# A change to a kernel

A Trainium2 kernel in raw Bass. Each change is traced through the code before it is run; then its result is given, and at the end why.

## The inputs

From the reference program:

~~~python
kernel_name = 'mk_hybrid_d2_jaxref_r8_c460b9'
~~~

The reference program's inputs, by name, type and shape:

~~~text
L0_attn_a_x: float32 [1, 2048, 256]
L0_attn_a_Wq: float32 [256, 256]
L0_attn_a_Wk: float32 [256, 256]
L0_attn_a_Wv: float32 [256, 256]
L0_attn_a_Wo: float32 [256, 256]
L0_attn_b_Wq: float32 [256, 256]
L0_attn_b_Wk: float32 [256, 256]
L0_attn_b_Wv: float32 [256, 256]
L0_attn_b_Wo: float32 [256, 256]
L0_ffn_w_gate: float32 [1024, 256]
L0_ffn_w_up: float32 [1024, 256]
L0_ffn_w_down: float32 [256, 1024]
L1_attn_a_W_attn: float32 [256, 768]
L1_attn_a_W_proj: float32 [256, 256]
L1_attn_a_lambda_q1: float32 [256]
L1_attn_a_lambda_k1: float32 [256]
L1_attn_a_lambda_q2: float32 [256]
L1_attn_a_lambda_k2: float32 [256]
L1_attn_b_Wkv: float32 [256, 64]
L1_attn_b_Wkup: float32 [64, 256]
L1_attn_b_Wvup: float32 [64, 256]
L1_attn_b_Wq: float32 [256, 256]
L1_attn_b_Wqr: float32 [256, 64]
L1_attn_b_Wkr: float32 [64, 64]
L1_attn_b_Wo: float32 [256, 256]
L1_ffn_weight: float32 [256, 256]
L1_ffn_scale: float32 [256]
~~~

## The kernel

This version passes the check below. Parts that the changes do not touch are left out, as marked.

~~~python
from contextlib import ExitStack
import numpy as np
import concourse.bass as bass
from concourse import mybir
F32 = mybir.dt.float32
BF16 = mybir.dt.bfloat16
I32 = mybir.dt.int32
ALU = mybir.AluOpType
ACT = mybir.ActivationFunctionType
AX = mybir.AxisListType
P = 128
T, D, HID = 2048, 256, 1024
H, DH = 16, 16
NB = T // P
CH = 512
NC = T // CH
BPC = CH // P
KD = D // P
HG = 4
NG = H // HG
W1 = 1024
PARTS = 3
SROWS = 6 * DH
MROW = SROWS
KROWS = SROWS + PARTS
# ... lines 26 to 33 left out
LAG = 2
SETS = 3
RING2 = 3
class Count:
    def __init__(self, base=0):
        self.base, self.k = base, 0
    def next(self):
        self.k += 1
        return self.base + self.k
class Layer:
    def __init__(self, name, causal, zeros, rope, sem):
        self.name, self.causal, self.zeros, self.rope = name, causal, zeros, rope
        self.units = []
        self.chunk_last = []
        for c in range(NC):
            for sb in range(BPC * (c + 1) if causal else NB):
                self.units.append(("s", c, sb, max(0, sb - BPC * c) * P if causal else 0))
            if zeros:
# ... lines 52 to 63 stand in the diff
        self.masked = [u for u, x in enumerate(self.units) if x[0] == "m" or (x[0] == "s" and self.diagonal(u))]
# ... lines 65 to 81 stand in the diff
        self.slot_free = s("slot_free")
        self.neg_ready = s("neg_ready")
        self.score_ready = s("score_ready")
        self.exp_done = s("exp_done")
        self.mask_done = s("mask_done")
        self.pv_done = s("pv_done")
        self.out_saved = s("out_saved")
        self.v_ready = s("v_ready")
        self.suffix_ready = s("suffix_ready")
        self.chain = s("chain")
# ... lines 92 to 131 stand in the diff
    nc.disable_value_cache = True
    ctx = ExitStack()
    with ctx:
        def sb(name, shape, dt=F32):
            return ctx.enter_context(nc.sbuf_tensor(name, shape, dt))
        def sem(name):
            return ctx.enter_context(nc.semaphore(name))
        X = sb("X", [P, NB, D])
        HT = sb("HT", [P, NC, KD, CH])
        ON = HT[:].rearrange("p c k t -> p (c k t)").rearrange("p (b d) -> p b d", d=D)
        VALL = sb("VALL", [P, NB, D])
        VG = sb("VG", [P, NB, HG, 2 * DH])
        QF = sb("QF", [P, 2 * HG * T // 2])
        KF = sb("KF", [P, 2 * HG * T // 2])
        QS = QF[:].bitcast(BF16)
        KS = KF[:].bitcast(BF16)
        PF = sb("PF", [P, SETS * HG * CH])
        PT = PF[:].rearrange("p (u j t) -> p u j t", u=SETS, j=HG)
        WA = sb("WA", [P, 6144])
        WB = sb("WB", [P, 4096])
        WC = sb("WC", [P, 3072])
        MASKS = sb("MASKS", [P, 2, W1], BF16)
        JUNK = sb("JUNK", [P, W1], BF16)
        OS = sb("OS", [P, CH])
        IDF = sb("IDF", [P, P])
# ... lines 157 to 166 stand in the diff
        NW = sb("NW", [P, 8, BPC])
        LAM = sb("LAM", [P, 8])
        QSC = sb("QSC", [P, 1])
        SEL = sb("SEL", [P, 2])
        PS = ctx.enter_context(nc.psum_tensor("PS", [P, 8 * CH], F32))
        bank = lambda b, n=CH, o=0: PS[:, b * CH + o:b * CH + o + n]
        GT = QF[:, 0:4096].rearrange("p (m t) -> p m t", t=CH)
# ... lines 174 to 192 left out
        WAT = WB[:, 0:1536].rearrange("p (k n) -> p k n", k=KD)
# ... lines 194 to 203 left out
        RS = WA[:, 0:5120].bitcast(BF16).rearrange("p (i t) -> p i t", t=T)
        ROPE_Q, ROPE_K = (0, 1, 2), (3, 3, 4)
# ... lines 206 to 213 left out
        scr = {(L.name, w): nc.dram_tensor(f"parts_{L.name}_{w}", (PARTS, D, T), BF16, kind="Internal").ap()
# ... lines 215 to 217 left out
        x_ins = [x_in] + [sem(f"x_in{c}") for c in range(1, NC)]
# ... lines 219 to 248 left out
        PROJ = {"p0": (L0, W0, T ** -0.5), "p1": (L1, W1A, None), "p2": (L2, W2, (DH + ROPE) ** -0.5)}
# ... lines 250 to 254 left out
        for kind, steps in PROGRAM:
# ... lines 256 to 259 left out
            for i, (k, c) in enumerate(steps):
                steps[i] = (k, c, d_total, a_total)
                d_total += BANKS[k][0]
                a_total += BANKS[k][1]
                if pending:
                    a_total += KD
                    HT_AT.append(a_total)
# ... lines 267 to 275 stand in the diff
        @block.sync
        def _(sp):
            xv = a["x"].rearrange("o (b p) d -> p (o b) d", p=P)
            for c in range(NC):
                sp.dma_start(X[:, BPC * c:BPC * (c + 1), :], xv[:, BPC * c:BPC * (c + 1), :]).then_inc(x_ins[c], 16)
# ... lines 281 to 290 left out
            sp.dma_start(SEL[:], a["rows"]).then_inc(lam_in, 16)
            parts = Count()
            def parts_to_dram(dst, rows):
                n = parts.next() - 1
                sp.wait_ge(parts_ready, n + 1)
                sp.dma_start(dst, STG[0:rows, n % 2, :, :]).then_inc(parts_out[n % 2], 16)
            def project(kind, c):
                L = PROJ[kind][0]
                t = slice(c * CH, (c + 1) * CH)
                for w, e in PARTS_ORDER:
                    parts_to_dram(scr[L.name, w][:, e * P:(e + 1) * P, t].rearrange("i f t -> f i t"), P)
# ... lines 302 to 348 stand in the diff
                    if kind == "A":
                        sp.wait_ge(L0.pv_done, NG * L0.n_unit)
                        for dst, src in ((W2["q"], km(a["L1b_q"])), (W2["o"], km(a["L1b_o"])), (WN, km(a["hyp_w"])),
                                         (SCALE, a["hyp_scale"].partition_broadcast(P)),
                                         (WKV, km(a["kv"])), (WKUP, a["kup"]), (WVUP, a["vup"])):
                            sp.dma_start(dst, src).then_inc(w2_in, 16)
                        half = ROPE // 2
                        for i in range(2):
                            for h in range(2):
                                o = half * (h if i == 0 else 1 - h)
                                dst = slice(o, o + half)
                                src = slice(half * h, half * (h + 1))
                                sp.dma_start(WQR[i][:, :, dst], km(a["qr"])[:, :, src]).then_inc(w2_in, 16)
                                sp.dma_start(WKR[i][:, dst], a["kr"][:, src]).then_inc(w2_in, 16)
                    continue
                for k, c, d0, a0 in steps:
# ... lines 365 to 368 left out
                    if (k, c) == ("p2", 0):
                        sp.wait_ge(L1.pv_done, NG * L1.n_unit)
# ... lines 371 to 374 left out
                    if k == "hypout":
                        sp.wait_ge(x_done, c + 1)
                        ov = out.rearrange("o (b p) d -> p (o b) d", p=P)
                        sp.dma_start(ov[:, BPC * c:BPC * (c + 1), :], X[:, BPC * c:BPC * (c + 1), :]).then_inc(out_dma, 16)
            sp.wait_ge(out_dma, 16 * NC)
        @block.gpsimd
        def _(pool):
            g_ = nc.gpsimd
            order = Count()
            def link(ins):
                ins.then_inc(gp, 1)
                pool.wait_ge(gp, order.next())
            consts = Count()
            def constant(ins):
                ins.then_inc(const_ready, 1)
                pool.wait_ge(const_ready, consts.next())
            link(g_.memset(IDF[:], 0.0))
            link(g_.affine_select(out=IDF[:], in_=IDF[:], compare_op=ALU.not_equal, fill=1.0, base=0,
                                  pattern=[[-1, P]], channel_multiplier=1))
            constant(g_.tensor_copy(IDB[:], IDF[:]))
            link(g_.memset(MASKS[:, 0, :], 1.0))
            constant(g_.affine_select(out=MASKS[:, 0, W1 - P:W1], in_=MASKS[:, 0, W1 - P:W1], compare_op=ALU.is_ge, fill=0.0,
                                      base=0, pattern=[[-1, P]], channel_multiplier=1))
            constant(g_.tensor_scalar(MASKS[:, 1, :], MASKS[:, 0, :], -1.0, -LOWEST, ALU.add, ALU.mult))
            link(g_.memset(ONESEL[:], 0.0))
            constant(g_.memset(ONESEL[MROW:KROWS, :], 1.0))
# ... lines 401 to 407 stand in the diff
                n = parts.next() - 1
                pool.wait_ge(split_ready, n + 1)
                link(g_.tensor_copy(STG[0:rows, n % 2, 1, :], TA[0:rows, n % 2, :]))
                g_.tensor_tensor(STG[0:rows, n % 2, 2, :], TA[0:rows, n % 2, :], STG[0:rows, n % 2, 1, :], ALU.subtract)\
                    .then_inc(parts_ready, 1)
            def stage(L, g):
                chain = Count(g * (NB - 1))
                quarter = NB // 4
                for i in range(4):
                    b = slice(quarter * i, quarter * (i + 1))
# ... lines 418 to 449 stand in the diff
                    L = att[kind]
                    pool.wait_ge(a_free, A_COUNT[kind])
                    with pool.Fori(0, NG) as g:
                        stage(L, g)
                    continue
                for k, c, d0, a0 in steps:
                    if (k, c) == ("p1", 0):
                        pool.wait_ge(w1_in, 32)
                        half = D // 2
                        for n, w in enumerate(("q", "k")):
                            for i in range(2):
                                dst = W1A[w].rearrange("p k (h i d) -> p k h i d", i=2, d=DH // 2)[:, :, :, i, :]
                                o = (2 * i + n) * half
                                src = WAT[:, :, o:o + half].rearrange("p k (h d) -> p k h d", d=DH // 2)
                                for kk in range(KD):
                                    g_.tensor_copy(dst[:, kk], src[:, kk]).then_inc(perm_done, 1)
# ... lines 466 to 472 left out
        def _(pe):
            mm = nc.tensor.matmul
# ... lines 475 to 521 left out
            def main(k, c, d0, a0):
                ht = lambda kk: HT[:, c, kk, :]
                blk = lambda i: slice(i * P, (i + 1) * P)
                if k not in ("o0", "o1", "o2"):
                    pe.wait_ge(a_free, HT_AT[NC * (norms.k // NC - 1) + c])
                if k in ("p0", "p1"):
                    L, W, _ = PROJ[k]
# ... lines 529 to 536 left out
                if k == "p2":
                    L, W, _ = PROJ[k]
# ... lines 539 to 545 left out
                    for e in range(KD):
                        b = d_bank()
                        mm(bank(b), WKUP[:, e * P:(e + 1) * P], CKV[:, c % 2, :], start=True, stop=True).then_inc(d_ready, 1)
# ... lines 549 to 551 left out
                    for i in range(2):
                        b = d_bank()
                        mm(bank(b)[0:ROPE], WKR[i], CKV[:, c % 2, :], start=True, stop=True).then_inc(d_ready, 1)
# ... lines 555 to 563 left out
                if k == "ffn":
# ... lines 565 to 568 left out
                    for h in range(BPC // 2):
                        b = d_bank()
                        for i in range(2):
                            for m in range(HID // P):
                                if h == 0 and i == 0:
                                    pe.wait_ge(d_free, d0 + 2 * m + 2)
                                ins = mm(bank(b, D, i * D), GT[:, m, blk(2 * h + i)], WDT[:, m, :], start=m == 0, stop=m == HID // P - 1)
                        ins.then_inc(d_ready, 1)
                if k == "lin":
                    for e in range(KD):
                        for w in ("v", "k", "q"):
                            b, ready = (a_bank(), a_ready) if w == "v" else (d_bank(), d_ready)
                            over_k(bank(b), lambda kk: WL[w][:, kk, e * P:(e + 1) * P], ht).then_inc(ready, 1)
                    pe.wait_ge(d_free, d0 + 2 * KD)
# ... lines 583 to 644 stand in the diff
                        first, last = u == 0 or u - 1 in L.chunk_last, u in L.chunk_last
                        if first and c == 0:
                            pe.wait_ge(L.v_ready, group * 4 + 1)
                        if kind == "s" and sb_ % 4 == 0 and c == (sb_ // 4 if L.causal else 0):
                            pe.wait_ge(L.v_ready, group * 4 + (sb_ // 4 + 1))
                        if kind == "e" and c == 0:
                            pe.wait_ge(L.suffix_ready, (group + 1) * (NB - 1))
                        if first and c > 0:
                            pe.wait_ge(L.out_saved, group * NC + c)
                        if kind == "m" or L.diagonal(u):
                            pe.wait_ge(L.mask_done, group * L.n_mask + (L.mask_no[u] + HG))
                        else:
                            pe.wait_ge(L.exp_done, group * L.n_exp + (L.exp_no[u] + HG))
                        pieces = [(off, CH)] if kind == "s" else [(i * P, (i + 1) * P) for i in range(BPC)]
                        for i, (t0, t1) in enumerate(pieces):
                            for j in range(HG):
                                V = VG[:, sb_, j, :] if kind == "s" else (FG if kind == "e" else VG)[:, BPC * c + i, j, :]
                                ins = mm(PS[32 * j:32 * j + 2 * DH, 7 * CH + t0:7 * CH + t1], V, PT[:, u % SETS, j, t0:t1],
                                         start=first, stop=last, tile_position=(0, 32 * j), skip_group_check=True)
                        ins.then_inc(L.pv_done, 1)
            def attention(L):
                pe.wait_ge(d_free, D_COUNT[L_KEY[L.name]])
                pe.wait_ge(a_free, A_COUNT[L_KEY[L.name]])
# ... lines 668 to 680 stand in the diff
            norms = Count()
            for kind, steps in PROGRAM:
                if steps is None:
                    attention(att[kind])
                    continue
                pending = None
                if kind == "" and steps[0][0] == "o1":
# ... lines 688 to 697 left out
        def _(act):
# ... lines 699 to 701 left out
            def take(dst, src_of, scale=1.0, rows=P):
                n = na.next() - 1
                act.wait_ge(a_ready, n + 1)
                src = src_of(4 + n % 4)
# ... lines 706 to 708 left out
            def weight_copies():
                for w in (WGT, WUT):
                    for k in range(KD):
                        for m in range(2):
                            take(w[:, k, m * CH:(m + 1) * CH], bank).then_inc(a_free, 1)
# ... lines 714 to 717 left out
            def main(k, c, d0, a0):
# ... lines 719 to 729 left out
                if k in ("p0", "p1", "p2"):
                    for h in range(2):
                        b0 = BPC * c + 2 * h
                        take(VALL[:, b0:b0 + 2, :], lambda b: bank(b).rearrange("p (b d) -> p b d", d=D)).then_inc(a_free, 1)
# ... lines 734 to 751 left out
            for kind, steps in PROGRAM:
                if steps is None:
                    L = att[kind]
                    with act.Fori(0, NG) as g:
                        for u in L.exps:
                            for j in range(HG):
                                n = L.exp_no[u] + j
                                off = L.units[u][3]
                                act.wait_ge(L.score_ready, g * L.n_exp + (n + 1))
                                if j == 0 and u >= SETS:
                                    act.wait_ge(L.pv_done, g * L.n_unit + (u - SETS + 1))
                                if j == 0 and u >= SETS and L.units[u - SETS][0] == "e":
                                    act.wait_ge(L.mask_done, g * L.n_mask + (L.mask_no[u - SETS + 1] + HG))
                                sc.activation(PT[:, u % SETS, j, off:CH], bank(4 + n % RING2, CH - off), ACT.Exp).then_inc(L.exp_done, 1)
# ... lines 766 to 773 left out
        def _(dve):
            v = nc.vector
            order = Count()
            nd = Count()
            c_tanh, c_parts, c_n2 = Count(), Count(), Count()
            def link(*ins):
# ... lines 780 to 782 left out
                dve.wait_ge(vc, order.k)
# ... lines 784 to 807 left out
            def residual(c):
                for h in range(2):
                    b = bank_in()
                    x = X[:, BPC * c + 2 * h:BPC * c + 2 * h + 2, :]
                    ins = v.tensor_tensor(x, bank(b).rearrange("p (b d) -> p b d", d=D), x, ALU.add)
# ... lines 813 to 822 left out
            def main(k, c, d0, a0):
                if k in PROJ:
# ... lines 825 to 839 left out
                    if L.rope:
# ... lines 841 to 843 left out
                        for w in "qk":
                            s = float(scale) if w == "q" else 1.0
                            n = c_parts.next() - 1
                            for i, tab in enumerate((COS, SIN)):
                                b = bank_in()
                                v.scalar_tensor_tensor(out=RA[:, i, :], in0=bank(b)[0:ROPE], scalar=s, in1=tab[:, t],
                                                       op0=ALU.mult, op1=ALU.mult).then_inc(d_free, 1)
# ... lines 851 to 855 left out
                if k == "ffn":
                    for m in range(HID // P):
# ... lines 858 to 860 left out
                        v.scalar_tensor_tensor(out=TA[:, n % 2, :], in0=TH[:, n % 2, :], scalar=1.0, in1=bank(bg),
                                               op0=ALU.add, op1=ALU.mult).then_inc(d_free, 1)
                        dve.wait_ge(d_free, nd.k)
                        bu = bank_in()
                        v.scalar_tensor_tensor(out=GT[:, m, :], in0=TA[:, n % 2, :], scalar=0.5, in1=bank(bu),
                                               op0=ALU.mult, op1=ALU.mult).then_inc(d_free, 1)
                    residual(c)
                if k == "lin":
                    for e in range(KD):
# ... lines 870 to 872 left out
                        v.tensor_tensor(TA[:, n % 2, :], bank(b), VS[:, n % 2, :], ALU.mult).then_inc(d_free, 1)
# ... lines 874 to 880 left out
                        ins = v.scalar_tensor_tensor(out=VH[:, e, :], in0=bank(b), scalar=float(D) ** 0.5 / T, in1=CUM[:, c % 2, e, :],
# ... lines 882 to 886 left out
                if k in ("hyp", "hypout"):
                    if (k, c) == ("hyp", 0):
                        dve.wait_ge(w2_in, 16 * 15)
                    for h in range(2):
                        b = bank_in()
                        v.tensor_tensor(Y2[:, 2 * h:2 * h + 2, :], bank(b).rearrange("p (b d) -> p b d", d=D),
                                        SCALE.unsqueeze(1).to_broadcast([P, 2, D]), ALU.mult).then_inc(d_free, 1)
# ... lines 894 to 910 left out
                    for i in range(BPC):
                        x = X[:, BPC * c + i, :]
                        done.append(v.scalar_tensor_tensor(out=x, in0=Y2[:, i, :], scalar=NW[:, 7, i:i + 1], in1=x,
                                                           op0=ALU.mult, op1=ALU.add))
                    if k == "hypout":
                        done[-1].then_inc(x_done, 1)
# ... lines 917 to 939 stand in the diff
                                                         accum_out=dst)
                        else:
# ... lines 942 to 958 stand in the diff
                    if step[0] == "otr":
# ... lines 960 to 966 stand in the diff
                dve.wait_ge(lam_in, 16 * 5)
                link(*[v.tensor_tensor_reduce(out=JUNK[:, i * D:(i + 1) * D], in0=LV[:, 2 * i, :], in1=LV[:, 2 * i + 1, :], scale=1.0, scalar=0.0,
                                              op0=ALU.mult, op1=ALU.add, accum_out=LAM[:, i:i + 1]) for i in range(2)])
                v.tensor_copy(LAM[:, 4:6], LAM[:, 0:2]).then_inc(lam_dots, 1)
                dve.wait_ge(lam_exp, 1)
                link(v.tensor_tensor(LAM[:, 6:7], LAM[:, 2:3], LAM[:, 3:4], ALU.subtract))
                link(v.tensor_scalar(LAM[:, 6:7], LAM[:, 6:7], LAMBDA_INIT, -DIFF_SCALE, ALU.add, ALU.mult))
                link(v.tensor_scalar(LAM[:, 7:8], SEL[:, 0:1], DIFF_SCALE, None, ALU.mult))
                v.scalar_tensor_tensor(out=QSC[:], in0=SEL[:, 1:2], scalar=LAM[:, 6:7], in1=LAM[:, 7:8], op0=ALU.mult,
# ... lines 976 to 986 stand in the diff
                if steps is None:
                    attention(att[kind])
                    continue
                for k, c, d0, a0 in steps:
# ... lines 991 to 997 left out
_NAMES = {"x": "L0_attn_a_x", "L0a_q": "L0_attn_a_Wq", "L0a_k": "L0_attn_a_Wk", "L0a_v": "L0_attn_a_Wv", "L0a_o": "L0_attn_a_Wo",
# ... lines 999 to 1004 left out
def _shape_constants():
# ... lines 1006 to 1008 left out
    first = (np.arange(P) % DH < DH // 2).astype(np.float32)
    return {"cos": np.concatenate([cos, cos]), "sin": np.concatenate([-sin, sin]), "rows": np.stack([first, 1 - first], 1)}
def kernel(**inputs):
# ... lines 1012 to 1014 left out
    given = {k: np.ascontiguousarray(inputs[n]) for k, n in _NAMES.items()}
# ... lines 1016 to 1021 left out
~~~

## The check

Each version is built for the chip and then run in the instruction-level simulator with its race detector on. The run must end, and the outputs must be finite and agree with the reference within bounds. A version can fail by a data race, a semaphore race, a deadlock, NaN or inf, wrong values, a read of memory that it has not written, or a refusal by the build. The simulator fills memory that was never written with NaN and refuses most reads of bytes that still belong to an earlier tile. The race detector takes semaphore waits and drains, with what follows from them, as order. Queue order serves between TensorE's matmuls and transposes, except in the row-tile case below; on another engine it does not order a compute instruction's write after an earlier compute instruction's read, whatever the distance. It also counts as data races, when nothing orders them, two engines on one PSUM bank and 32-partition quadrant, reads included; two matmuls from different row tiles of one tiling mode into one bank and quadrant; and two Pool instructions in which different Q7 cores both read or both write the same 16 partitions, the cores being counted from each operand's start partition. A wait on an engine's compute instruction covers its earlier compute instructions. Most reads of SBUF or PSUM bytes last written under another tensor's name are refused, padding included.

## Change 1, to the kernel above

~~~diff
--- before.py
+++ after.py
@@ -52,12 +52,11 @@
                 self.units += [("e", c, None, 0), ("m", c, None, 0)]
             self.chunk_last.append(len(self.units) - 1)
         self.jobs = []
-        for j in range(HG):
-            for tb in range(NB):
-                end = (tb + 1) * P if causal else T
-                for i, s0 in enumerate(range(0, end, W1)):
-                    w = min(W1, end - s0)
-                    self.jobs.append((j, tb, i, s0, w, causal and s0 + w == end))
+        for tb in range(NB):
+            end = (tb + 1) * P if causal else T
+            for i, s0 in enumerate(range(0, end, W1)):
+                w = min(W1, end - s0)
+                self.jobs += [(j, tb, i, s0, w, causal and s0 + w == end) for j in range(HG)]
         self.exps = [u for u, x in enumerate(self.units) if x[0] != "m"]
         self.exp_no = {u: HG * n for n, u in enumerate(self.exps)}
         self.n_exp = HG * len(self.exps)
@@ -65,17 +64,16 @@
         self.mask_no = {u: HG * n for n, u in enumerate(self.masked)}
         self.n_mask = HG * len(self.masked)
         self.n_unit = len(self.units)
-        self.first = self.plan_first()
-        self.stage = self.plan(True)
-        self.last = self.plan(False)
-        ring = ("max", "mtr", "otr")
-        self.r_first = sum(s[0] in ring for s in self.first)
-        self.r_stage = sum(s[0] in ring for s in self.stage)
+        self.chunk_first = [0] + [u + 1 for u in self.chunk_last[:-1]]
+        self.plan()
+        ring = lambda steps: sum(s[0] in ("mtr", "otr") or (s[0] == "max" and s[2] == 0) for s in steps)
+        self.r_first, self.r_stage = ring(self.first), ring(self.stage)
         assert self.r_first % 2 == 0 and self.r_stage % 2 == 0
-        self.chain_first = CHAIN_NEG
-        self.chain_stage = CHAIN_NEG + NC * CHAIN_OUT
+        n_first = sum(s[0] == "neg" for s in self.first)
+        self.chain_first = n_first * CHAIN_NEG
+        self.chain_stage = NC * (CHAIN_NEG + CHAIN_OUT)
         s = lambda x: sem(f"{name}_{x}")
-        self.stack_in = [s(f"stack_in{j}") for j in range(HG)]
+        self.stack_in = s("stack_in")
         self.max_rows_in = s("max_rows_in")
         self.rope_in = s("rope_in")
         self.slot_ready = s("slot_ready")
@@ -92,40 +90,64 @@
     def diagonal(self, u):
         kind, c, sb, off = self.units[u]
         return self.causal and kind == "s" and sb >= BPC * c
-    def plan_first(self):
-        return [("max", n) for n in range(len(self.jobs))] + [("neg",), ("mtr", 0), ("mtr", 1)]
-    def plan(self, with_next):
-        n = self.n_unit
-        ahead = [("max", i) for i in range(len(self.jobs))] if with_next else []
-        total, steps, given = len(ahead), [], 0
-        late = []
-        cost = [0.25 * (CH - x[3]) / P if x[0] == "s" else 0.8 for x in self.units]
-        whole, run = sum(cost), 0.0
-        negged = not with_next
-        for u in range(n + LAG):
-            if u < n:
-                if self.units[u][0] != "m":
-                    steps.append(("score", u))
-                run += cost[u]
-            want = min(total, int(total * (run / whole - 0.04) / 0.86)) if u >= 2 else 0
-            while given < want:
-                steps.append(ahead[given])
-                given += 1
-            if given == total and not negged:
-                steps.append(("neg",))
-                late.append((u + 2, ("mtr", 0)))
-                late.append((u + 2, ("mtr", 1)))
-                negged = True
+    def plan(self):
+        width = lambda u: (CH - self.units[u][3]) / CH
+        rope = 4 if self.rope else 1
+        ones, chunk_end = [], {}
+        for n, (j, tb, i, s0, w, diag) in enumerate(self.jobs):
+            for x in range(0, w, CH):
+                ones.append((rope * min(CH, w - x) / CH, ("max", n, x // CH)))
+            if n + 1 == len(self.jobs) or self.jobs[n + 1][1] // BPC > tb // BPC:
+                c = tb // BPC
+                ones += [(0.5, ("neg", c)), (4.0, ("mtr", c))]
+                chunk_end[c] = sum(x[0] for x in ones)
+        total = sum(x[0] for x in ones)
+        twos = []
+        for u in range(self.n_unit + LAG):
+            if u < self.n_unit and self.units[u][0] != "m":
+                r = rope if self.units[u][0] == "s" else 1
+                twos += [(r * width(u), ("score", u, j)) for j in range(HG)]
             if u >= LAG:
-                steps.append(("pv", u - LAG))
-                if u - LAG in self.chunk_last:
-                    c = self.chunk_last.index(u - LAG)
+                k = u - LAG
+                twos.append((4.3 * width(k) if self.units[k][0] == "s" else 6.0, ("pv", k)))
+        whole = sum(x[0] for x in twos)
+        start, run = {}, 0.0
+        for cost, step in twos:
+            if step[0] == "score" and step[1] in self.chunk_first and step[2] == 0:
+                start[self.chunk_first.index(step[1])] = run / whole
+            run += cost
+        lead = max(chunk_end[c] - start[c] * total for c in range(NC)) + MARGIN * total
+        n_lead, run = 0, 0.0
+        while run < lead:
+            run += ones[n_lead][0]
+            n_lead += 1
+        slots = lambda k: sum(s[0] == "mtr" or (s[0] == "max" and s[2] == 0) for _, s in ones[:k])
+        while slots(n_lead) % 2 or (ones[n_lead][1][0] == "max" and ones[n_lead][1][2] > 0) or ones[n_lead][1][0] == "mtr":
+            n_lead += 1
+        self.first = [s + (0,) for _, s in ones[:n_lead]]
+        def merge(ahead):
+            steps, late, run, given, at = [], [], 0.0, 0.0, 0
+            for cost, step in twos:
+                while at < len(ahead) and (given < run / whole * total or late):
+                    if late and not (ahead[at][1][0] == "max" and ahead[at][1][2] > 0):
+                        break
+                    given += ahead[at][0]
+                    steps.append(ahead[at][1])
+                    at += 1
+                if late and late[0][0] <= run:
+                    steps.append(late.pop(0)[1])
+                steps.append(step)
+                run += cost
+                if step[0] == "pv" and step[1] in self.chunk_last:
+                    c = self.chunk_last.index(step[1])
                     steps.append(("save", c))
-                    late.append((u + 1, ("otr", c)))
-            for at, step in [x for x in late if x[0] <= u]:
-                steps.append(step)
-            late = [x for x in late if x[0] > u]
-        return steps + [x[1] for x in late]
+                    late.append((run + 6.0, ("otr", c)))
+            steps += [s for _, s in ahead[at:]]
+            return steps + [s for _, s in late]
+        rest = [(x, s + (0,)) for x, s in ones[n_lead:]]
+        self.stage = merge(rest + [(x, s + (1,)) for x, s in ones[:n_lead]])
+        self.last = merge(rest)
+MARGIN = 0.04
 CHAIN_NEG = 4
 CHAIN_OUT = 1
 def build(nc, a, out):
@@ -157,10 +179,10 @@
         IDB = sb("IDB", [P, P], BF16)
         ONE = sb("ONE", [P, 1])
         ONESEL = sb("ONESEL", [P, P], BF16)
-        MP = sb("MP", [P, 2, HG * NB])
-        MX = sb("MX", [P, 2, HG * NB])
-        NM = sb("NM", [P, 4, HG * NB], BF16)
-        MR = sb("MR", [P, 2, P], BF16)
+        MP = sb("MP", [P, 2, NC, HG * BPC])
+        MX = sb("MX", [P, 2, HG * BPC])
+        NM = sb("NM", [P, PARTS, HG * BPC], BF16)
+        MR = sb("MR", [P, P], BF16)
         RZ = sb("RZ", [P, BPC, HG])
         ST = sb("ST", [P, BPC, 6])
         MV = sb("MV", [P, BPC, 2])
@@ -267,9 +289,10 @@
                 pending = k in HAS_NORM
         L_KEY = {"a": "A", "b": "B", "c": "C"}
         block = ctx.enter_context(nc.Block())
-        STACK_DMAS = 16 * 9
+        STACK_DMAS = 16 * 12
+        ROW_DMAS = 16 * PARTS
         PARTS_ORDER = [("q", 0), ("q", 1), ("k", 0), ("k", 1)]
-        N_CONST = 9
+        N_CONST = 8
         passed = {n: sem(f"passed_{n}") for n in ("sp", "pool", "dve")}
         def settled(name, engine):
             engine.sem_inc(passed[name], 1)
@@ -302,47 +325,49 @@
                 if L.rope:
                     for w in "qk":
                         parts_to_dram(scr_r[w][:, :, t].rearrange("i f t -> f i t"), ROPE)
-            def load_head(L, j, row, slot):
-                q, k = scr[L.name, "q"], scr[L.name, "k"]
-                rows = lambda w, i, n=1: w[i:i + n, bass.ds(row, DH), :]
-                s = bass.ds(slot, T)
-                for n, i in enumerate((0, 0, 0, 1, 1, 2)):
-                    sp.dma_start(QS[n * DH:(n + 1) * DH, s], rows(q, i)).then_inc(L.stack_in[j], 16)
-                sp.dma_start(KS[0:3 * DH, s], rows(k, 0, 3)).then_inc(L.stack_in[j], 16)
-                sp.dma_start(KS[3 * DH:5 * DH, s], rows(k, 0, 2)).then_inc(L.stack_in[j], 16)
-                sp.dma_start(KS[5 * DH:6 * DH, s], rows(k, 0)).then_inc(L.stack_in[j], 16)
-            def max_rows(L, parity, ring_base):
-                sp.wait_ge(L.slot_free, ring_base)
+            def load_stacks(L, group, parity):
+                def rows(w, i):
+                    x = scr[L.name, w][i, bass.ds(group * (HG * DH), HG * DH), :]
+                    return x.rearrange("(j d) t -> d j t", d=DH)
+                for dst, w, order in ((QS, "q", (0, 0, 0, 1, 1, 2)), (KS, "k", (0, 1, 2, 0, 1, 0))):
+                    for n, i in enumerate(order):
+                        x = dst[n * DH:(n + 1) * DH, bass.ds(parity * (HG * T), HG * T)]
+                        sp.dma_start(x.rearrange("d (j t) -> d j t", j=HG), rows(w, i)).then_inc(L.stack_in, 16)
+            def max_rows(L, parity, c, ring):
+                sp.wait_ge(L.slot_free, ring)
                 settled("sp", sp)
+                n = HG * BPC
                 for i in range(PARTS):
-                    dst = QS[MROW + i:MROW + i + 1, bass.ds(parity * HG * T, HG * T)]
-                    src = MR[64 * (i % 2):64 * (i % 2) + 64, i // 2, :]
-                    sp.dma_start(dst.rearrange("o (n t) -> o n t", t=P), src).then_inc(L.max_rows_in, 16)
+                    dst = QS[MROW + i:MROW + i + 1, bass.ds(parity * (HG * T), HG * T)].rearrange("o (j t) -> (o j) t", j=HG)
+                    sp.dma_start(dst[:, c * CH:(c + 1) * CH], MR[i * n:(i + 1) * n, :]).then_inc(L.max_rows_in, 16)
+            def rows_of(L, steps, group, base):
+                ring = 0
+                for step in steps:
+                    if step[0] in ("mtr", "otr") or (step[0] == "max" and step[2] == 0):
+                        ring += 1
+                    if step[0] == "mtr":
+                        max_rows(L, (group + step[2]) & 1, step[1], base + ring)
             def attention(L):
                 for i in range(2):
                     sp.wait_ge(parts_out[i], 16 * ((parts.k + 1 - i) // 2))
-                for j in range(HG):
-                    load_head(L, j, j * DH, j * T)
+                load_stacks(L, 0, 0)
                 if L.rope:
                     rq, rk = scr_r["q"], scr_r["k"]
                     for i, (top, bottom) in enumerate(((rq[0], rq[0]), (rq[1], rq[1]), (rq[0], rq[2]), (rk[0], rk[1]), (rk[2], rk[0]))):
                         sp.dma_start(RS[0:ROPE, i, :], top).then_inc(L.rope_in, 16)
                         sp.dma_start(RS[ROPE:P, i, :], bottom).then_inc(L.rope_in, 16)
-                for j in range(HG):
-                    sp.wait_ge(L.stack_in[j], STACK_DMAS)
-                    load_head(L, j, (HG + j) * DH, (HG + j) * T)
-                at = max(i for i, s in enumerate([s for s in L.stage if s[0] in ("max", "mtr", "otr")]) if s[0] == "mtr") + 1
-                max_rows(L, 0, L.r_first)
+                sp.wait_ge(L.stack_in, STACK_DMAS)
+                load_stacks(L, 1, 1)
+                rows_of(L, L.first, 0, 0)
                 with sp.Fori(0, NG - 2) as g:
-                    sp.wait_ge(L.max_rows_in, (g + 1) * 16 * PARTS)
-                    max_rows(L, 1 - (g & 1), g * L.r_stage + (L.r_first + at))
+                    rows_of(L, L.stage, g, g * L.r_stage + L.r_first)
                     sp.wait_ge(L.pv_done, (g + 1) * L.n_unit)
+                    sp.wait_ge(L.stack_in, (g + 2) * STACK_DMAS)
                     settled("sp", sp)
-                    for j in range(HG):
-                        sp.wait_ge(L.stack_in[j], (g + 2) * STACK_DMAS)
-                        settled("sp", sp)
-                        load_head(L, j, (g + 2) * (HG * DH) + j * DH, (g & 1) * (HG * T) + j * T)
-                max_rows(L, (NG - 1) & 1, (NG - 2) * L.r_stage + L.r_first + at)
+                    load_stacks(L, g + 2, g & 1)
+                g = NG - 2
+                rows_of(L, L.stage, g, g * L.r_stage + L.r_first)
+                rows_of(L, L.last, g + 1, (g + 1) * L.r_stage + L.r_first)
             for kind, steps in PROGRAM:
                 if steps is None:
                     attention(att[kind])
@@ -401,7 +426,6 @@
             constant(g_.memset(ONE[:], 1.0))
             constant(g_.memset(VG[:, :, :, DH:2 * DH], 1.0))
             constant(g_.memset(FG[:, NB - 1, :, :], 0.0))
-            constant(g_.memset(NM[:, 3, :], 0.0))
             constant(g_.memset(KS[MROW:KROWS, :], 1.0))
             parts = Count()
             def split(rows):
@@ -418,32 +442,30 @@
                     src = VALL[:, b, bass.ds(g * (HG * DH), HG * DH)].rearrange("p b (j d) -> p b j d", d=DH)
                     g_.tensor_copy(VG[:, b, :, 0:DH], src).then_inc(L.v_ready, 1)
                 for step in L.stage:
-                    if step[0] != "score" and step[0] != "pv":
+                    if step[0] != "score":
                         continue
-                    u = step[1]
+                    _, u, j = step
                     kind, c, sb_, off = L.units[u]
-                    if step[0] == "score" and L.diagonal(u):
-                        for j in range(HG):
-                            tile = PT[:, u % SETS, j, off:off + P]
-                            pool.wait_ge(L.exp_done, g * L.n_exp + (L.exp_no[u] + j + 1))
-                            settled("pool", pool)
-                            g_.affine_select(out=tile, in_=tile, compare_op=ALU.is_ge, fill=0.0, base=0,
-                                             pattern=[[1, P]], channel_multiplier=-1).then_inc(L.mask_done, 1)
-                    if step[0] == "score" and kind == "e":
-                        if c == 0:
+                    if L.diagonal(u):
+                        tile = PT[:, u % SETS, j, off:off + P]
+                        pool.wait_ge(L.exp_done, g * L.n_exp + (L.exp_no[u] + j + 1))
+                        settled("pool", pool)
+                        g_.affine_select(out=tile, in_=tile, compare_op=ALU.is_ge, fill=0.0, base=0,
+                                         pattern=[[1, P]], channel_multiplier=-1).then_inc(L.mask_done, 1)
+                    if kind == "e":
+                        if c == 0 and j == 0:
                             pool.wait_ge(L.v_ready, g * 4 + 4)
                             for b in range(NB - 2, -1, -1):
                                 g_.tensor_tensor(FG[:, b], FG[:, b + 1], VG[:, b + 1], ALU.add).then_inc(L.suffix_ready, 1)
                                 pool.wait_ge(L.suffix_ready, chain.next())
                         m = u + 1
-                        if m >= SETS:
+                        if m >= SETS and j == 0:
                             pool.wait_ge(L.pv_done, g * L.n_unit + (m - SETS + 1))
-                        for j in range(HG):
-                            pool.wait_ge(L.exp_done, g * L.n_exp + (L.exp_no[u] + j + 1))
-                            settled("pool", pool)
-                            v = lambda s: PT[:, s, j, :].rearrange("p (b t) -> p b t", t=P)
-                            g_.affine_select(out=v(m % SETS), in_=v(u % SETS), compare_op=ALU.is_ge, fill=0.0, base=-1,
-                                             pattern=[[0, BPC], [-1, P]], channel_multiplier=1).then_inc(L.mask_done, 1)
+                        pool.wait_ge(L.exp_done, g * L.n_exp + (L.exp_no[u] + j + 1))
+                        settled("pool", pool)
+                        v = lambda s: PT[:, s, j, :].rearrange("p (b t) -> p b t", t=P)
+                        g_.affine_select(out=v(m % SETS), in_=v(u % SETS), compare_op=ALU.is_ge, fill=0.0, base=-1,
+                                         pattern=[[0, BPC], [-1, P]], channel_multiplier=1).then_inc(L.mask_done, 1)
                 pool.wait_ge(L.pv_done, (g + 1) * L.n_unit)
             for kind, steps in PROGRAM:
                 if steps is None:
@@ -583,62 +605,60 @@
                     token_major(lambda kk, i: VH[:, kk, blk(i)], lambda kk: OUTW[k][:, kk, :], KD, d_bank, d_ready)
                 if k in ("hyp", "hypout"):
                     token_major(lambda kk, i: HT[:, c, kk, blk(i)], lambda kk: WN[:, kk, :], KD, d_bank, d_ready)
-            def max_job(L, n, ring, off):
+            def max_piece(L, n, x, slot, off):
                 j, tb, i, s0, w, diag = L.jobs[n]
-                slot = (ring.k - 1) % 2 * 2
-                for x in range(0, w, CH):
-                    width = min(CH, w - x)
-                    q = QS[0:SROWS, bass.ds(off + (j * T + tb * P), P)]
-                    k = KS[0:SROWS, bass.ds(off + (j * T + s0 + x), width)]
-                    ins = mm(bank(slot + x // CH, width), q, k, start=True, stop=not L.rope)
-                    if L.rope:
-                        for r in range(3):
-                            ins = mm(bank(slot + x // CH, width), RS[:, ROPE_Q[r], tb * P:(tb + 1) * P],
-                                     RS[:, ROPE_K[r], s0 + x:s0 + x + width], start=False, stop=r == 2)
-                return ins
-            def attention_steps(L, steps, group, ring, off1, off2, group1):
-                job = 0
+                s0, width = s0 + x * CH, min(CH, w - x * CH)
+                ins = mm(bank(slot + x, width), QS[0:SROWS, off + j * T + tb * P:off + j * T + (tb + 1) * P],
+                         KS[0:SROWS, off + j * T + s0:off + j * T + s0 + width], start=True, stop=not L.rope)
+                if L.rope:
+                    for r in range(3):
+                        ins = mm(bank(slot + x, width), RS[:, ROPE_Q[r], tb * P:(tb + 1) * P],
+                                 RS[:, ROPE_K[r], s0:s0 + width], start=False, stop=r == 2)
+                if (x + 1) * CH >= w:
+                    ins.then_inc(L.slot_ready, 1)
+            def attention_steps(L, steps, group, base):
+                ring = Count(base)
                 for step in steps:
-                    if step[0] in ("max", "mtr", "otr"):
+                    if step[0] in ("mtr", "otr") or (step[0] == "max" and step[2] == 0):
                         n = ring.next()
-                        if not (type(n) is int and n <= 2):
+                        if n > 2:
                             pe.wait_ge(L.slot_free, n - 2)
-                        slot = (ring.k - 1) % 2 * 2
+                        slot = (n - 1) % 2 * 2
                     if step[0] == "max":
-                        if L.jobs[step[1]][1:3] == (0, 0):
-                            pe.wait_ge(L.stack_in[L.jobs[step[1]][0]], (group1 + 1) * STACK_DMAS)
-                        max_job(L, step[1], ring, off1).then_inc(L.slot_ready, 1)
+                        _, job, x, nxt = step
+                        if job == 0 and x == 0:
+                            pe.wait_ge(L.stack_in, (group + nxt + 1) * STACK_DMAS)
+                        max_piece(L, job, x, slot, (group + nxt) % 2 * HG * T)
                     if step[0] == "mtr":
-                        pe.wait_ge(L.neg_ready, group1 + 1)
-                        dst = bank(slot).bitcast(BF16)
-                        src = NM[:, 2 * step[1]:2 * step[1] + 2, :].rearrange("p i n -> p (i n)")
-                        nc.tensor.transpose(dst[:, 0:P], src, IDB[:]).then_inc(L.slot_ready, 1)
+                        pe.wait_ge(L.neg_ready, (group + step[2]) * NC + step[1] + 1)
+                        dst = bank(slot).bitcast(BF16)[0:PARTS * HG * BPC, 0:P]
+                        nc.tensor.transpose(dst, NM[:].rearrange("p i n -> p (i n)"), IDB[:]).then_inc(L.slot_ready, 1)
                     if step[0] == "otr":
                         pe.wait_ge(L.out_saved, group * NC + (step[1] + 1))
                         for i in range(BPC):
                             ins = nc.tensor.transpose(bank(slot, P, i * P), OS[:, i * P:(i + 1) * P], IDF[:])
                         ins.then_inc(L.slot_ready, 1)
                     if step[0] == "score":
-                        u = step[1]
+                        _, u, j = step
                         kind, c, sb_, off = L.units[u]
-                        if u == 0:
-                            pe.wait_ge(L.max_rows_in, (group + 1) * 16 * PARTS)
-                        for j in range(HG):
-                            n = L.exp_no[u] + j
-                            if n >= RING2:
-                                pe.wait_ge(L.exp_done, group * L.n_exp + (n - RING2 + 1))
-                            q = QS[0:KROWS, bass.ds(off2 + (j * T + c * CH + off), CH - off)]
-                            dst = bank(4 + n % RING2, CH - off)
-                            if kind == "e":
-                                ins = mm(dst, ONESEL[0:KROWS, :], q, start=True, stop=True)
-                            else:
-                                k = KS[0:KROWS, bass.ds(off2 + (j * T + sb_ * P), P)]
-                                ins = mm(dst, k, q, start=True, stop=not L.rope)
-                                if L.rope:
-                                    for r in range(3):
-                                        ins = mm(dst, RS[:, ROPE_K[r], sb_ * P:(sb_ + 1) * P],
-                                                 RS[:, ROPE_Q[r], c * CH + off:(c + 1) * CH], start=False, stop=r == 2)
-                            ins.then_inc(L.score_ready, 1)
+                        off2 = group % 2 * HG * T + j * T
+                        if u in L.chunk_first and j == 0:
+                            pe.wait_ge(L.max_rows_in, (group * NC + c + 1) * ROW_DMAS)
+                        n = L.exp_no[u] + j
+                        if n >= RING2:
+                            pe.wait_ge(L.exp_done, group * L.n_exp + (n - RING2 + 1))
+                        q = QS[0:KROWS, off2 + c * CH + off:off2 + (c + 1) * CH]
+                        dst = bank(4 + n % RING2, CH - off)
+                        if kind == "e":
+                            ins = mm(dst, ONESEL[0:KROWS, :], q, start=True, stop=True)
+                        else:
+                            k = KS[0:KROWS, off2 + sb_ * P:off2 + (sb_ + 1) * P]
+                            ins = mm(dst, k, q, start=True, stop=not L.rope)
+                            if L.rope:
+                                for r in range(3):
+                                    ins = mm(dst, RS[:, ROPE_K[r], sb_ * P:(sb_ + 1) * P],
+                                             RS[:, ROPE_Q[r], c * CH + off:(c + 1) * CH], start=False, stop=r == 2)
+                        ins.then_inc(L.score_ready, 1)
                     if step[0] == "pv":
                         u = step[1]
                         kind, c, sb_, off = L.units[u]
@@ -668,13 +688,12 @@
                 pe.wait_ge(const_ready, N_CONST)
                 if L.rope:
                     pe.wait_ge(L.rope_in, 16 * 10)
-                attention_steps(L, L.first, None, Count(0), 0, None, 0)
+                attention_steps(L, L.first, 0, 0)
                 for g in range(NG - 1):
-                    off2 = (g & 1) * HG * T
-                    attention_steps(L, L.stage, g, Count(g * L.r_stage + L.r_first), HG * T - off2, off2, g + 1)
+                    attention_steps(L, L.stage, g, g * L.r_stage + L.r_first)
                 g = NG - 1
-                attention_steps(L, L.last, g, Count(g * L.r_stage + L.r_first), None, (g & 1) * HG * T, None)
-                pe.wait_ge(L.slot_free, g * L.r_stage + L.r_first + NC)
+                attention_steps(L, L.last, g, g * L.r_stage + L.r_first)
+                pe.wait_ge(L.slot_free, NG * L.r_stage)
                 pe.wait_ge(L.out_saved, NG * NC)
             pe.wait_ge(const_ready, 1)
             weight_transposes()
@@ -917,23 +936,26 @@
                         dve.wait_ge(x_done, c + 1)
                     else:
                         link(*done)
-            def attention_steps(L, steps, group, ring, group1, chain):
+            def attention_steps(L, steps, group, base, chain_base):
+                ring, chain = Count(base), Count(chain_base)
                 def clink(ins):
                     ins.then_inc(L.chain, 1)
                     dve.wait_ge(L.chain, chain.next())
                 for step in steps:
-                    if step[0] in ("max", "mtr", "otr"):
+                    if step[0] in ("mtr", "otr") or (step[0] == "max" and step[2] == 0):
                         n = ring.next()
+                        slot = (n - 1) % 2 * 2
+                        if step[0] != "max":
+                            dve.wait_ge(L.slot_ready, n)
+                    if step[0] == "max" and (step[2] + 1) * CH >= L.jobs[step[1]][4]:
+                        j, tb, i, s0, w, diag = L.jobs[step[1]]
                         dve.wait_ge(L.slot_ready, n)
-                        slot = (ring.k - 1) % 2 * 2
-                    if step[0] == "max":
-                        j, tb, i, s0, w, diag = L.jobs[step[1]]
                         src = PS[:, slot * CH:slot * CH + w]
-                        dst = MP[:, i, j * NB + tb:j * NB + tb + 1]
+                        m = j * BPC + tb % BPC
+                        dst = MP[:, i, tb // BPC, m:m + 1]
                         if diag:
-                            if not (type(n) is int and n == 1):
+                            if n > 1:
                                 dve.wait_ge(L.slot_free, n - 1)
-                            settled("dve", dve)
                             low = 0.0 if L.zeros and tb < NB - 1 else LOWEST
                             ins = v.tensor_tensor_reduce(out=JUNK[:, 0:w], in0=src, in1=MASKS[:, 0 if L.zeros else 1, W1 - w:W1],
                                                          scale=1.0, scalar=low, op0=ALU.mult if L.zeros else ALU.add, op1=ALU.max,
@@ -942,17 +964,20 @@
                             ins = v.reduce_max(dst, src, AX.X)
                         ins.then_inc(L.slot_free, 1)
                     if step[0] == "neg":
-                        dve.wait_ge(L.slot_free, ring.base + ring.k)
-                        clink(v.tensor_tensor(MX[:, 0, :], MP[:, 0, :], MP[:, 1, :], ALU.max))
+                        c = step[1]
+                        dve.wait_ge(L.slot_free, base + ring.k)
+                        clink(v.tensor_tensor(MX[:, 0, :], MP[:, 0, c, :], MP[:, 1, c, :], ALU.max))
                         clink(v.tensor_scalar(NM[:, 0, :], MX[:, 0, :], -1.0, None, ALU.mult))
                         clink(v.scalar_tensor_tensor(out=MX[:, 1, :], in0=MX[:, 0, :], scalar=-1.0, in1=NM[:, 0, :],
                                                      op0=ALU.mult, op1=ALU.subtract))
                         clink(v.tensor_copy(NM[:, 1, :], MX[:, 1, :]))
                         v.tensor_tensor(NM[:, 2, :], MX[:, 1, :], NM[:, 1, :], ALU.subtract).then_inc(L.neg_ready, 1)
                     if step[0] == "mtr":
-                        if step[1] == 0 and not (type(group1) is int and group1 == 0):
-                            dve.wait_ge(L.max_rows_in, group1 * (16 * PARTS))
-                        v.tensor_copy(MR[:, step[1], :], bank(slot).bitcast(BF16)[:, 0:P]).then_inc(L.slot_free, 1)
+                        count = (group + step[2]) * NC + step[1]
+                        if count > 0:
+                            dve.wait_ge(L.max_rows_in, count * ROW_DMAS)
+                        rows = PARTS * HG * BPC
+                        v.tensor_copy(MR[0:rows, :], bank(slot).bitcast(BF16)[0:rows, 0:P]).then_inc(L.slot_free, 1)
                     if step[0] == "save":
                         dve.wait_ge(L.pv_done, group * L.n_unit + (L.chunk_last[step[1]] + 1))
                         v.tensor_copy(OS[:], bank(7)).then_inc(L.out_saved, 1)
@@ -960,7 +985,8 @@
                         src = bank(slot).rearrange("p (b j d) -> p b j d", b=BPC, j=HG)
                         clink(v.reciprocal(RZ[:].unsqueeze(3), src[:, :, :, DH:DH + 1]))
                         b0 = BPC * step[1]
-                        dst = ON[:, b0:b0 + BPC, bass.ds(group * (HG * DH), HG * DH)].rearrange("p b (j d) -> p b j d", d=DH)
+                        f = group * HG * DH
+                        dst = ON[:, b0:b0 + BPC, f:f + HG * DH].rearrange("p b (j d) -> p b j d", d=DH)
                         v.tensor_tensor(dst, src[:, :, :, 0:DH], RZ[:].unsqueeze(3).to_broadcast([P, BPC, HG, DH]), ALU.mult)\
                             .then_inc(L.slot_free, 1)
             def lambdas():
@@ -976,11 +1002,11 @@
                                        op1=ALU.add).then_inc(lam_done, 1)
             def attention(L):
                 link(v.memset(MP[:], LOWEST))
-                attention_steps(L, L.first, None, Count(0), 0, Count(0))
-                with dve.Fori(0, NG - 1) as g:
-                    attention_steps(L, L.stage, g, Count(g * L.r_stage + L.r_first), g + 1, Count(g * L.chain_stage + L.chain_first))
+                attention_steps(L, L.first, 0, 0, 0)
+                for g in range(NG - 1):
+                    attention_steps(L, L.stage, g, g * L.r_stage + L.r_first, g * L.chain_stage + L.chain_first)
                 g = NG - 1
-                attention_steps(L, L.last, g, Count(g * L.r_stage + L.r_first), None, Count(g * L.chain_stage + L.chain_first))
+                attention_steps(L, L.last, g, g * L.r_stage + L.r_first, g * L.chain_stage + L.chain_first)
             dve.wait_ge(const_ready, N_CONST)
             lambdas()
             for kind, steps in PROGRAM:
~~~

### Trace

1. Hunks in order.
- Jobs: order becomes tb-major, `j` inner.
- Layer init: adds `chunk_first`; the ring counts a max job once, at its piece 0; chain bases change; `stack_in` becomes one semaphore.
- `plan`: ("max", n, x, nxt), ("neg", c, nxt), ("mtr", c, nxt), ("score", u, j).
- Buffers: MP [P,2,NC,16], MX [P,2,16], NM [P,3,16], MR [P,P].
- Constants: STACK_DMAS 192, ROW_DMAS 48, N_CONST 8.
- SP: `load_stacks`, `max_rows` per chunk, `rows_of`.
- Pool: the NM memset goes; masks follow score steps per `j`.
- PE: per-piece max matmuls, one transpose per chunk of 48 rows.
- DVE: `neg`/`mtr` per chunk, a Python loop instead of Fori.

2. Constants. The printed `constant(...)` calls are IDB, two MASKS, ONESEL, ONE, VG, FG and KS: 8 with NM gone. N_CONST = 8 agrees. NM parts 0, 1 and 2 are all written by `neg` before the transpose, so the removed zero column has no reader.

3. Ring totals. A causal layer has 8 row blocks with one job and 8 with two: 24*4 = 96 jobs, plus 4 mtr and 4 otr = 104. A non-causal layer has 128+8 = 136. `last` has r_stage - r_first, so it ends at 3*r_stage + r_first + r_stage - r_first = 4*r_stage. `pe.wait_ge(L.slot_free, NG * L.r_stage)` agrees. Chain: each stage has NC negs of 4 and NC otrs of 1, as `chain_stage` says; `chain_first` counts the negs in `first`.

4. Can an otr fall between pieces 0 and 1 of a job and take its slot? With `late` non-empty the while loop still emits continuation pieces (`or late`) and breaks only at something else; the otr is appended after that. `n_lead` also refuses to stop at a piece with x > 0 or at an mtr. In PE the score branch overwrites `n`, but max uses `slot`, which only ring steps set. In DVE, `n` and `slot` survive save steps. Pieces stay together.

5. Deadlock: is ("mtr", c) always issued before the first score of chunk c? At that score `given` >= start[c]*total, and `first` already holds at least lead >= chunk_end[c] - start[c]*total + 0.04*total. The sum passes chunk_end[c]. A pending otr halts `ahead`, but only for about 6 cost units after the save of chunk c-1, which follows the start of chunk c; the `s` units of causal chunk 1 alone cost about 6.5*8.3 = 54 with no rope. The halt is over and caught up before the next chunk start. No cycle from the schedule.

6. MR reuse. DVE before `MR[0:rows, :]`: `wait_ge(L.max_rows_in, count * ROW_DMAS)`, with count = (group + nxt)*NC + c. For count 0 there is no wait and no earlier DMA of this layer; an earlier layer's rows were awaited by its scores and so by pv_done. For count 5 it waits for 240 = 5*48. SP issues the next three DMAs only after the slot_free of that copy, so no later increments fill an earlier count. PE waits (group*4+c+1)*48: 48 first, 768 last.

7. Max rows in QS. Stage g, nxt=1 writes parity (g+1)&1, last read by scores of group g-1. SP ended iteration g-1 on `wait_ge(L.pv_done, g * n_unit)`, which covers earlier PE work. After Fori, stage 2 and last write parity 1 for group 3; iteration 1 waited for 2*n_unit, covering group 1. Chunk c+1 columns may be written while scores read chunk c columns: disjoint bytes. Max matmuls read partitions 0:96 only, rows go to 96..98.

8. Stacks. Group 0 adds 192; SP waits 192, then loads group 1. Iteration g waits pv_done (g+1)*n_unit and stack_in (g+2)*192, then loads g+2 into parity g&1. PE's nxt job 0 waits (g+2)*192, a load issued at the end of iteration g-1, so no circle. Row order q (0,0,0,1,1,2) and k (0,1,2,0,1,0) matches the removed loads; source row j*16+d of the group lands at partition n*16+d, column j*T.

9. MP/MX/NM. m = j*BPC + tb%BPC, at most 15. For causal tb < 8, MP[:,1] stays LOWEST from the memset. An MP rewrite for the next group comes after `neg` of the same chunk, whose first op is chained. NM[:,0] rewritten at neg c+1: DVE has passed mtr c's slot_ready, so the transpose has read NM and, through neg_ready, the last reader of MX[:,1] is done.

10. RZ with adjacent otrs in `last`, once `ahead` is empty: otr(3)'s reciprocal against otr(2)'s multiply. PE waits only slot_free n-2, which does not cover it. But PE also waits out_saved for save(3), a DVE instruction after that multiply; a wait covers earlier ones, and slot_ready carries it back. The same step orders OS, since otr(c) is handled before save(c+1). JUNK keeps `wait_ge(L.slot_free, n - 1)`.

11. PSUM. Slots are banks 0-1 and 2-3, scores 4-6, pv 7. Piece 1 writes slot+1 after piece 0's wait on n-2. The transpose output is [48,128] bf16 with an even unit-step run. DVE reads rows 0:48 from partition 0.

12. Pool: ACT still runs u then j, and scores keep that order, so `mask_done` counts hold. The pv_done wait at j == 0 stands before all four writes of set m%SETS.

13. The row DMA. `QS[...].rearrange("o (j t) -> (o j) t", j=HG)` then columns c*512..+512 gives [4,512] with step T in dim 0; the source is [16,128]. Element order agrees: j, then tb%4, then token. Is it legal? The partition dim has size 1 and is folded away. The Trainium skill warns that the DGE takes the partition from dim 0 and that later dims must not step partitions; here nothing leaves partition 96+i, but dim 0 steps 2048 elements instead of a row of 16384. The shapes also differ, as the removed [1,64,128] against [64,128] did, though only by a unit dim. No printed line refuses it; the builder's handling is unseen.

14. Weighing. Counters, slots and reuse all close. The riskiest new access is the row DMA, where a build refusal or misplaced rows is possible; its order is closed by `pe.wait_ge(L.max_rows_in, (group * NC + c + 1) * ROW_DMAS)`. The expectation is a pass.

Verdict before the run: it passes the check (chance of passing: 70 in 100).

### Result

The version was refused by the build.

~~~text
AssertionError: Cannot rearrange SBTensorHandle or PSumTensorHandle across different partitions
  line 373, in _: attention(att[kind])
  line 361, in attention: rows_of(L, L.first, 0, 0)
  line 349, in rows_of: max_rows(L, (group + step[2]) & 1, step[1], base + ring)
  line 341, in max_rows: dst = QS[MROW + i:MROW + i + 1, bass.ds(parity * (HG * T), HG * T)].rearrange("o (j t) -> (o j) t", j=HG)
~~~

## Trying a fix

The build stops at line 341, reached from `attention` (361), `rows_of` (349) and the program loop (373). Change 1's `.rearrange("o (j t) -> (o j) t", j=HG)` folds the partition axis `o`, size 1, with the free axis `j`; the builder refuses that fold on an SBUF tensor. Step 13 doubted this access but expected it to pass. The repair must leave `o` alone in dim 0. Merely keeping `o j t` would pair [1,4,512] with [16,128], and splitting 16 rows as 4 by 4 could step partitions in a later dim. One DMA per head pairs [1,4,128] with [4,128], the removed code's form. It makes 3*4 = 12 DMAs per chunk, so `ROW_DMAS` becomes 192. The other printed SBUF rearrangements keep their partition axis apart; `load_stacks` regroups rows only in DRAM.

~~~diff
--- before.py
+++ after.py
@@ -291,5 +291,5 @@
         block = ctx.enter_context(nc.Block())
         STACK_DMAS = 16 * 12
-        ROW_DMAS = 16 * PARTS
+        ROW_DMAS = 16 * PARTS * HG
         PARTS_ORDER = [("q", 0), ("q", 1), ("k", 0), ("k", 1)]
         N_CONST = 8
@@ -337,8 +337,9 @@
                 sp.wait_ge(L.slot_free, ring)
                 settled("sp", sp)
-                n = HG * BPC
                 for i in range(PARTS):
-                    dst = QS[MROW + i:MROW + i + 1, bass.ds(parity * (HG * T), HG * T)].rearrange("o (j t) -> (o j) t", j=HG)
-                    sp.dma_start(dst[:, c * CH:(c + 1) * CH], MR[i * n:(i + 1) * n, :]).then_inc(L.max_rows_in, 16)
+                    for j in range(HG):
+                        dst = QS[MROW + i:MROW + i + 1, bass.ds(parity * (HG * T) + (j * T + c * CH), CH)]
+                        r = (i * HG + j) * BPC
+                        sp.dma_start(dst.rearrange("o (b t) -> o b t", t=P), MR[r:r + BPC, :]).then_inc(L.max_rows_in, 16)
             def rows_of(L, steps, group, base):
                 ring = 0
~~~

Each destination keeps partition 96+i in dim 0 and splits only its 512 columns into 4 by 128. Source rows i*16+j*4 onward match `m = j * BPC + tb % BPC`. PE and DVE waits scale through `ROW_DMAS`, reaching 16*192 = 3072. New risks are 48 dynamic row DMAs in one Fori body, which may strain registers, and later faults that the refusal hid. The traced slot, stack and buffer orders stay unchanged, so a pass is somewhat likelier than not. Chance of passing: 66 in 100.

The patched version passed the check.

The pass confirms that the refused view was the only fault the check found. The patched version was not run on a chip. The patch cures the fault for the check and adds no wait; it gives up three large row DMAs per chunk for twelve small ones, which needs the `ROW_DMAS` rise to 192. That [1,4,512] against [16,128] would fail was never run, and register strain did not show.

## Why change 1 failed

The deciding rule comes from the builder's message: a rearrange of an `SBTensorHandle` or `PSumTensorHandle` may not group the partition axis with a free axis, and a size of 1 does not exempt it. The Trainium skill's SBUF page has a related rule, that an operand takes its partitions from dim 0 alone. Before the change, `"o (n t) -> o n t"` split only the free axis.

On a chip. The build refuses this version, so no program exists and nothing reaches a chip.

The trace in hindsight. Step 13 reached the right line and closed it wrongly. It said "The partition dim has size 1 and is folded away", an assumption about the builder with no printed line behind it. The same step noted that dim 0 would step 2048 elements instead of a row of 16384, and that is the sign that the partition axis had been lost.

The printed code gave a contrast. The removed `"o (n t) -> o n t"` keeps `o` alone in front, and the new loads in `load_stacks` do the same on the SBUF side with `"d (j t) -> d j t"`. Step 13 compared the new pair with the old one by shape alone, and did not note that the old view left the partition axis untouched.

Step 14 named a refusal as possible and still forecast a pass. The refused build tested none of the order and counts of steps 2 to 12. The patched version keeps that design, with 192 in place of 48 per chunk, and it passed.

To carry over. When a change adds a `rearrange` on an SBUF or PSUM tensor, check that neither side groups the partition letter with a free one. A one-partition slice gives no exemption in this builder.
